# A change to a kernel

A Trainium2 kernel in raw Bass. Each change is traced through the code before it is run; then its result is given, and at the end why.

## The inputs

From the reference program:

~~~python
kernel_name = 'mk_conv_attn_hybrid_d2_conv_nchw256_r2_79b051'
~~~

The reference program's inputs, by name, type and shape:

~~~text
x: float32 [16, 128, 32, 32]
L0_conv_dw0_w: float32 [128, 1, 3, 3]
L0_conv_dw0_bn: float32 [4, 128]
L0_conv_ffn0_w1: float32 [256, 128]
L0_conv_ffn0_bn1: float32 [4, 256]
L0_conv_ffn0_w2: float32 [128, 256]
L0_conv_ffn0_bn2: float32 [4, 128]
L0_conv_qkv_w: float32 [4, 64, 32]
L0_conv_qkv_bn: float32 [4, 4, 64]
L0_conv_qdw_w: float32 [64, 1, 5, 5]
L0_conv_qdw_bn: float32 [4, 64]
L0_conv_attn_bias: float32 [4, 49]
L0_conv_proj_w: float32 [128, 128]
L0_conv_proj_bn: float32 [4, 128]
L0_conv_dw1_w: float32 [128, 1, 3, 3]
L0_conv_dw1_bn: float32 [4, 128]
L0_conv_ffn1_w1: float32 [256, 128]
L0_conv_ffn1_bn1: float32 [4, 256]
L0_conv_ffn1_w2: float32 [128, 256]
L0_conv_ffn1_bn2: float32 [4, 128]
L1_attn_ln_gamma: float32 [128]
L1_attn_ln_beta: float32 [128]
L1_attn_Wq: float32 [128, 128]
L1_attn_bq: float32 [128]
L1_attn_Wk: float32 [128, 128]
L1_attn_bk: float32 [128]
L1_attn_Wv: float32 [128, 128]
L1_attn_bv: float32 [128]
L1_attn_Wpos: float32 [128, 128]
L1_attn_u_bias: float32 [4, 32]
L1_attn_v_bias: float32 [4, 32]
L1_attn_Wout: float32 [128, 128]
L1_attn_bout: float32 [128]
L1_ffn_Wg: float32 [128, 8]
L1_ffn_bg: float32 [8]
L1_ffn_W1: float32 [8, 128, 512]
L1_ffn_b1: float32 [8, 512]
L1_ffn_W2: float32 [8, 512, 128]
L1_ffn_b2: float32 [8, 128]
~~~

## The kernel

This version passes the check below. Parts that the changes do not touch are left out, as marked.

~~~python
from contextlib import ExitStack
import numpy as np
import concourse.bass as bass
from concourse import mybir
F32 = mybir.dt.float32
F32R = mybir.dt.float32r
ALU = mybir.AluOpType
ACT = mybir.ActivationFunctionType
AX = mybir.AxisListType
C = 128
T = 1024
P = 128
TT = T // P
# ... lines 14 to 17 left out
class Chain:
    def __init__(self, sem, per):
        self.sem, self.per = sem, per
    def begin(self, eng, n):
        self.eng, self.base, self.k = eng, n * self.per, 0
    def step(self, instruction):
        instruction.then_inc(self.sem, 1)
        self.k += 1
        self.eng.wait_ge(self.sem, self.base + self.k)
    def end(self):
        assert self.k == self.per, (self.k, self.per)
# ... lines 29 to 36 left out
def moe_phase(nc, NB, x_dram, out_dram, wg, bg, w1, b1, w2, b2, ident_dram, lower_dram):
# ... lines 38 to 43 left out
    with ExitStack() as ctx:
# ... lines 45 to 89 left out
        turn = flat(turn_ps[:])
        turn_tiles = turn.rearrange("p (t c) -> p t c", t=TT)
# ... lines 92 to 104 left out
        x_loaded = [sem(f"x{k}_loaded") for k in range(2)]
# ... lines 106 to 109 left out
        def wait_rest(eng, n, g):
            q, m = divmod(g, MC)
            if m == MC - 1:
                eng.wait_ge(rest_by_vector, 2 * E * n + q + 1)
            else:
                eng.wait_ge(rest_by_pool, 2 * E * (MC - 1) * n + (MC - 1) * q + m + 1)
        def image_loop(eng, pieces, run):
            for at in sorted(pieces):
                pieces[at](0, 0, True)
            def ahead(n, k):
                return lambda at: pieces[at](n, k, False) if at in pieces else None
            run(0, 0, ahead(1, 1))
            if NB > 4:
                with eng.Fori(1, NB - 4, 2) as n:
                    run(n, 1, ahead(n + 1, 0))
                    run(n + 1, 0, ahead(n + 2, 1))
            if NB > 2:
                run(NB - 3, 1, ahead(NB - 2, 0))
                run(NB - 2, 0, ahead(NB - 1, 1))
            run(NB - 1, 1, lambda at: None)
        @block.sync
        def _(sp):
# ... lines 132 to 143 left out
            def load(n, k):
                sp.dma_start(x[k][:], x_dram[n]).then_inc(x_loaded[k], 16)
# ... lines 146 to 152 left out
            def run(n, k, ahead):
                more = not (isinstance(n, int) and n == NB - 1)
                if not (isinstance(n, int) and n == 0):
                    sp.wait_ge(stored, 16 * n)
                if not (isinstance(n, int) and n >= NB - 2):
# ... lines 158 to 169 left out
            image_loop(sp, {0: store_rows}, run)
            sp.wait_ge(stored, 16 * NB)
        @block.gpsimd
        def _(pool):
# ... lines 174 to 188 left out
            image_loop(pool, {15: powers}, run)
        @block.scalar
        def _(act):
# ... lines 192 to 194 left out
            def high(n, k, first):
                act.wait_ge(norm_turned, n + 1)
                act.activation(xnh[k][:], turn, ACT.Copy).then_inc(high_ready, 1)
            def gates(n, k, first):
                act.wait_ge(gates_turned, n + 1)
                act.activation(gateT[k][:], turn[0:E, :], ACT.Copy).then_inc(gateT_ready, 1)
            def run(n, k, ahead):
                for g in range(CHUNKS):
# ... lines 203 to 206 left out
                    elif not (isinstance(n, int) and n == 0):
# ... lines 208 to 215 left out
            image_loop(act, {10: square, 28: high, 44: weigh, 58: gates}, run)
        @block.vector
        def _(dve):
# ... lines 219 to 244 left out
            def low(n, k, first):
                dve.wait_ge(norm_turned, n + 1)
                dve.wait_ge(high_ready, n + 1)
                dve.tensor_tensor(xnl[k][:], turn, raw(xnh[k][:]), ALU.subtract).then_inc(low_ready, 1)
# ... lines 249 to 307 left out
            image_loop(dve, {8: centre, 14: variance, 19: normalise, 30: low, 40: gating, 48: gate_of_best}, run)
        @block.tensor
        def _(pe):
            def turn_x(n, k, first):
                pe.wait_ge(x_loaded[k], 8 * (n - k) + 16)
                if not first:
                    pe.wait_ge(gateT_ready, n)
                for t in range(TT):
                    last = pe.transpose(turn[:, t * P:(t + 1) * P], x[k][:, t * P:(t + 1) * P], ident[:])
                last.then_inc(x_turned, 1)
            def turn_norm(n, k, first):
                pe.wait_ge(normed, n + 1)
                for t in range(TT):
                    last = pe.transpose(turn[:, t * P:(t + 1) * P], xc[:, t, :], ident[:])
# ... lines 322 to 332 left out
            def turn_gates(n, k, first):
                pe.wait_ge(gates_ready, n + 1)
                for t in range(TT):
                    last = pe.transpose(turn[0:E, t * P:(t + 1) * P], logit[:, t, :], ident[:])
                last.then_inc(gates_turned, 1)
            def run(n, k, ahead):
                def biases():
                    pe.wait_ge(gateT_ready, n + 1)
                    for half in range(2):
                        part = slice(half * HALF, (half + 1) * HALF)
                        if not (isinstance(n, int) and n == 0):
# ... lines 344 to 375 left out
            image_loop(pe, {6: turn_x, 26: turn_norm, 38: logits, 56: turn_gates}, run)
# ... lines 377 to 385 left out
def attention_phase(nc, NB, x_dram, y_dram, gamma, beta, w_qkv, bq, bk, bv, u_bias, v_bias, pos_stack, pos_t,
                    w_out, b_out, ident_dram, rot_dram, keys_dram, masks_dram, heads_dram):
    SCALE = 1.0 / float(np.sqrt(C))
    with ExitStack() as ctx:
# ... lines 390 to 442 left out
        x_loaded, squared, var_ready, rstd_ready, normed = (
            sem(s) for s in ("x_loaded", "squared", "var_ready", "rstd_ready", "normed"))
# ... lines 445 to 457 left out
        before = {0: ["R0"], 1: ["R1"], 2: ["M1"], 3: ["M2"], 4: ["M3"], 5: ["M4"], 6: ["M6"], 7: ["X"]}
        after = {1: ["M0"], 5: ["M5"], 6: ["M7"]}
        image_items = {(0, 1): "V", (0, 3): "TX", (1, 0): "O", (1, 3): "TN", (2, 0): "Q", (2, 2): "K"}
        first_items = ["TX", "TN", "Q", "K", "R0", "R1"] + [f"M{i}" for i in range(TT)] + ["X"]
# ... lines 462 to 468 left out
        OF_NEXT_IMAGE = ("TX", "TN", "Q", "K")
        FIRST = len(first_items)
        def is_first(n):
            return isinstance(n, int) and n == 0
        def is_last(n):
            return isinstance(n, int) and n == NB - 1
        def number_of(n, name, h=None):
            ahead = order[:order.index((name, h))]
            if is_first(n):
                return FIRST + sum(other != "O" for other, _ in ahead)
            if is_last(n):
                ahead = [other for other in ahead if other[0] not in OF_NEXT_IMAGE]
            return FIRST - 1 + len(order) * n + len(ahead)
        def prepared_number(n, name):
            return first_items.index(name) if is_first(n) else number_of(n - 1, name)
        left_out = len(OF_NEXT_IMAGE) + 2 + TT + 1
        LAST_O = FIRST - 1 + len(order) * NB - left_out
        def image_loop(eng, prologue, step):
            for number, item in enumerate(first_items):
                prologue(item, number)
            def image(n):
                number = number_of(n, *order[0])
                for h in range(HEADS):
                    for i in range(STEPS):
                        placed = []
                        for names in (before[i], after.get(i, []) + ([image_items[h, i]] if (h, i) in image_items else [])):
                            numbered = []
                            for name in names:
                                by_head = name not in ("V", "O") + OF_NEXT_IMAGE
                                if is_last(n) and (name in OF_NEXT_IMAGE or (by_head and h == HEADS - 1)):
                                    continue
                                if is_first(n) and name == "O":
                                    continue
                                image_of = n - 1 if name == "O" else n + 1 if name in OF_NEXT_IMAGE or (by_head and h == HEADS - 1) else n
                                numbered.append((name, number, image_of, (h + 1) % HEADS))
                                number = number + 1
                            placed.append(numbered)
                        step(n, h, i, *placed)
            image(0)
            if NB > 2:
                with eng.Fori(1, NB - 1) as n:
                    image(n)
            image(NB - 1)
        @block.sync
        def _(sp):
# ... lines 514 to 532 left out
            sp.dma_start(x[:], x_dram[0]).then_inc(x_loaded, 16)
# ... lines 534 to 537 left out
            def image(n):
                if not is_last(n):
                    sp.wait_ge(scratch_filled, prepared_number(n, "TX") + 1)
                    sp.dma_start(x[:], x_dram[n + 1]).then_inc(x_loaded, 16)
                if not is_first(n):
                    sp.wait_ge(scores_done, HEADS * STEPS * n)
                    load_stack(HEADS - 1)
                    sp.wait_ge(scratch_read, number_of(n, "O") + 1)
                    sp.dma_start(y_dram[n - 1], y[:]).then_inc(stored, 16)
                    sp.wait_ge(stored, 16 * n)
                sp.dma_start(y[:], x_dram[n]).then_inc(y_loaded, 16)
                if not is_last(n):
                    sp.wait_ge(k_low, n + 2)
                    for h in range(HEADS - 1):
                        if h:
                            sp.wait_ge(scores_done, HEADS * STEPS * n + STEPS * (h + 1))
                        load_stack(h)
            image(0)
            if NB > 2:
                with sp.Fori(1, NB - 1) as n:
                    image(n)
            image(NB - 1)
# ... lines 560 to 563 left out
        def _(pool):
# ... lines 565 to 576 left out
            def prologue(item, number):
# ... lines 578 to 583 left out
            def step(n, h, i, before, after):
# ... lines 585 to 591 left out
                if not (is_first(n) and h == 0 and i == 0):
                    rest_of(J - 1, i - 1)
                if (h, i) == (0, 5) and not is_last(n):
                    rstd_of(n + 1)
            image_loop(pool, prologue, step)
            rest_of(HEADS * STEPS * NB - 1, STEPS - 1)
        @block.scalar
        def _(act):
# ... lines 600 to 602 left out
            def consume(item, number, image, head):
                if item in ("V", "TN", "Q", "K"):
                    act.wait_ge(scratch_filled, number + 1)
                if item == "V":
                    act.activation(vals[:, :, :, 0, :], values_in_scratch, ACT.Copy).then_inc(values_high, 1)
                elif item == "TN":
                    act.activation(z, scratch[:, 0:T], ACT.Identity, bias=vec[:, 1:2], scale=vec[:, 0:1]).then_inc(scratch_read, 1)
                elif item == "Q":
                    act.activation(qk[:], scratch[:, 0:T], ACT.Identity, bias=bias_q[:]).then_inc(scratch_read, 1)
                elif item == "K":
                    act.wait_ge(q_low, image + 1)
# ... lines 614 to 617 left out
            def prologue(item, number):
# ... lines 619 to 627 left out
            def take_sums(hh):
                act.wait_ge(sums_done, STEPS * hh + STEPS)
                if not is_first(hh):
# ... lines 631 to 633 left out
            def step(n, h, i, before, after):
                J = HEADS * STEPS * n + STEPS * h + i
                act.wait_ge(scores_done, J + 1)
                if not is_first(n) or STEPS * h + i >= 2:
# ... lines 638 to 641 left out
                if not (is_first(n) and h == 0 and i == 0):
                    high_of(J - 1, i - 1, early=is_first(n) and h == 0 and i < 3)
                for item in before:
                    consume(*item)
                if i == 1 and not (is_first(n) and h == 0):
# ... lines 647 to 649 left out
                if (h, i) == (0, 4) and not is_last(n):
                    square(n + 1)
            image_loop(act, prologue, step)
# ... lines 653 to 655 left out
        def _(dve):
# ... lines 657 to 684 left out
            def rotate(half, number, image, head):
                part = slice(half * HALF, (half + 1) * HALF)
                rot_chain.begin(dve, 2 * (HEADS * image + head) + half)
# ... lines 688 to 696 left out
            def consume(item, number, image, head):
                if item[0] == "R":
                    rotate(int(item[1]), number, image, head)
                elif item[0] == "M":
# ... lines 701 to 704 left out
                elif item == "TX":
                    norm_chain.begin(dve, image)
# ... lines 707 to 710 left out
                elif item == "X":
                    dve.wait_ge(scratch_filled, number + 1)
                    dve.tensor_copy(qs[3 * DH:3 * DH + 1, head, :], scratch[0:1, 0:T]).then_inc(scratch_read, 1)
                elif item == "V":
                    dve.wait_ge(values_high, image + 1)
                    dve.tensor_tensor(vals[:, :, :, 2, :], values_in_scratch, raw(vals[:, :, :, 0, :]), ALU.subtract).then_inc(scratch_read, 1)
                elif item == "O":
                    dve.wait_ge(scratch_filled, number + 1)
                    dve.wait_ge(y_loaded, 16 * image + 16)
# ... lines 720 to 733 left out
            def split_q(n):
                dve.wait_ge(scratch_read, prepared_number(n, "Q") + 1)
                if not is_first(n):
# ... lines 737 to 745 left out
            def divide_sums(hh, h, stage):
# ... lines 747 to 752 left out
                elif stage == 1:
                    context_chain.step(dve.tensor_copy(by_block[low, :, :], col_bcast(recip[low, :], DH)))
                    dve.transpose(recip_all[:], flat(by_block[low, :, :])).then_inc(turned_back, 1)
                elif stage == 2:
# ... lines 757 to 761 left out
            def prologue(item, number):
# ... lines 763 to 766 left out
                elif item == "TN":
                    split_z(0)
                elif item == "Q":
                    split_q(0)
                elif item == "K":
                    split_k(0)
            later = {(0, 5): variance, (0, 7): normalise, (1, 4): split_z, (2, 1): split_q, (2, 3): split_k}
            def step(n, h, i, before, after):
# ... lines 775 to 778 left out
                if 2 <= i < 6 and not (is_first(n) and h == 0):
                    divide_sums(HEADS * n + h - 1, (h - 1) % HEADS, i - 2)
                if (h, i) in later and not is_last(n):
                    later[h, i](n + 1)
            image_loop(dve, prologue, step)
# ... lines 784 to 787 left out
        def _(pe):
# ... lines 789 to 848 left out
            def fill(item, number, image, head):
                pe.wait_ge(scratch_read, number)
                if item == "TX":
                    pe.wait_ge(x_loaded, 16 * image + 16)
                    for t in range(TT):
                        last = pe.transpose(scratch[:, t * P:(t + 1) * P], x[:, t * P:(t + 1) * P], ident[:])
                elif item == "TN":
                    pe.wait_ge(normed, image + 1)
                    for t in range(TT):
                        last = pe.transpose(scratch[:, t * P:(t + 1) * P], xc[:, t, :], ident[:])
                elif item in ("Q", "K"):
                    pe.wait_ge(z_low, image + 1)
# ... lines 861 to 863 left out
                elif item == "V":
                    last = total_up(scratch, [(t * P, (t + 1) * P, b[:, t * P:(t + 1) * P], a[:, 2, :])
                                              for a, b in ((wh, zh), (wl, zh), (wh, zl)) for t in range(TT)])
                elif item[0] == "R":
                    part = slice(int(item[1]) * HALF, (int(item[1]) + 1) * HALF)
                    pe.wait_ge(stack_loaded[head], 96 * (image + 1))
                    last = total_up(scratch, [(s * HALF, (s + 1) * HALF, posw[:, head, s, :], qs[0:3 * DH, head, part])
                                              for s in range(2)])
                elif item[0] == "M":
                    if item == "M0":
                        pe.wait_ge(rot_chain.sem, 6 * (HEADS * image + head) + 3)
                    if item == "M3":
                        pe.wait_ge(rot_chain.sem, 6 * (HEADS * image + head) + 6)
                    last = maxima(head, int(item[1]))
                elif item == "X":
                    for t in range(TT):
                        last = pe.transpose(scratch[0:1, t * P:(t + 1) * P], neg_max[:, t:t + 1], ident[:])
                elif item == "O":
                    pe.wait_ge(context_ready, HEADS * (image + 1))
# ... lines 883 to 885 left out
            def sum_values(n, h, i):
                J = HEADS * STEPS * n + STEPS * h + i
                pe.wait_ge(weights_ready, J + 1)
                if i == 0:
                    if h == 0:
                        pe.wait_ge(scratch_read, number_of(n, "V") + 1)
                    if not (is_first(n) and h == 0):
# ... lines 893 to 899 left out
            def step(n, h, i, before, after):
                J = HEADS * STEPS * n + STEPS * h + i
                if not (is_first(n) and h == 0 and i == 0):
# ... lines 903 to 913 left out
                elif h:
                    sum_values(n, h - 1, STEPS - 2 + i)
                elif not is_first(n):
# ... lines 917 to 919 left out
            image_loop(pe, lambda item, number: fill(item, number, 0, 0), step)
# ... lines 921 to 923 left out
SIDE = 32
# ... lines 925 to 933 left out
BN = ("dw0", "ffn0_in0", "ffn0_in1", "ffn0_out", "q", "k_first", "k_second", "value", "qdw", "proj",
      "dw1", "ffn1_in0", "ffn1_in1", "ffn1_out")
AT_WINDOW_SCALE = 0.25
def conv_phase(nc, NB, x_dram, y_dram, bn_dram, taps_dram, qtaps_dram, ffn_in_dram, ffn_out_dram, qk_dram, v_dram,
               proj_dram, bias_dram, group_dram, ident_dram):
    with ExitStack() as ctx:
# ... lines 940 to 947 left out
        taps, qtaps = sb("taps", [P, 2, 9]), sb("qtaps", [P, 25])
# ... lines 949 to 955 left out
        xp = sb("xp", [P, SIDE + 2, SIDE + 2])
# ... lines 957 to 972 left out
        x3 = sb("x3", [P, SIDE + 2, SIDE + 2])
        x4 = sb("x4", [P, T])
        branch4 = sb("branch4", [P, T])
        y = sb("y", [P, T])
        zero = [xp[:], x2[:], x3[:], qp[:], q[:, SLOTS * QROW:], keys[0][:], keys[1][:], values[:], prob[:], gshift[:, 1:2]]
        ZEROED, LOADED = len(zero), 11 * 16
        NT = 4
        tile = [ctx.enter_context(nc.psum_tensor(f"conv_tile{r}", [P, 2 * HALF], F32)) for r in range(NT)]
        loaded, const_set, zeroed, root_ready, fold_step, folded = (
            sem(s) for s in ("loaded", "const_set", "zeroed", "root_ready", "fold_step", "folded"))
        tile_filled = [sem(f"tile{r}_filled") for r in range(NT)]
        tile_used = [sem(f"tile{r}_used") for r in range(NT)]
        x_loaded, moments_ready, gvar_ready, grstd_ready, xp_ready, x1_ready = (
            sem(s) for s in ("x_loaded", "moments_ready", "gvar_ready", "grstd_ready", "xp_ready", "x1_ready"))
        x2_ready, xw_ready, shifted, exps_ready = (
            sem(s) for s in ("x2_ready", "xw_ready", "shifted", "exps_ready"))
        x3_ready, x4_ready, xo_loaded, y_step, y_ready, stored = (
            sem(s) for s in ("x3_ready", "x4_ready", "xo_loaded", "y_step", "y_ready", "stored"))
        moment_chain = Chain(sem("moment_step"), 3)
        group_chain = Chain(sem("group_step"), 3)
        conv0_chain = Chain(sem("conv0_step"), 8)
        conv1_chain = Chain(sem("conv1_step"), 8)
# ... lines 995 to 1030 stand in the diff
            return j // 10 * HALF + j % 10 * WIN
        def col(t, name):
            k = BN.index(name)
            return t[:, k:k + 1]
        def image(t):
            return t[:].rearrange("p (r c) -> p r c", c=SIDE)
        @block.sync
        def _(sp):
            for to, of in ((ident[:], ident_dram), (group[:], group_dram), (bnp[:], bn_dram), (taps[:], taps_dram),
                           (qtaps[:], qtaps_dram), (w_in[:], ffn_in_dram), (w_out[:], ffn_out_dram), (w_qk[:], qk_dram),
# ... lines 1041 to 1053 stand in the diff
            image_loop(sp, lambda: None, turn, lambda: store(NB - 1))
            sp.wait_ge(stored, 16 * NB)
        def used(eng, where):
            eng.wait_ge(tile_used[where[0]], where[1] + 1)
# ... lines 1058 to 1064 stand in the diff
        def _(pool):
            pool.memset(minus_half[:], -0.5).then_inc(const_set, 1)
            pool.wait_ge(const_set, 1)
            pool.wait_ge(fold_step, 1)
            pool.tensor_tensor(root[:], root[:], minus_half[:], ALU.pow).then_inc(root_ready, 1)
            def group_root(n):
                pool.wait_ge(gvar_ready, n + 1)
                pool.tensor_tensor(grstd[:], gvar[:], minus_half[:, 0:1], ALU.pow).then_inc(grstd_ready, 1)
            def add_branch(n):
                used(pool, prepared(n, "F0c"))
                if not is_first(n):
                    pool.wait_ge(x3_ready, n)
                pool.tensor_tensor(x2[:, 0:SIDE, 0:SIDE], image(branch), image(x1), ALU.add).then_inc(x2_ready, 1)
            def add_last(n):
                used(pool, last_ffn(n, "F1c"))
                if not is_first(n):
                    pool.wait_ge(stored, 16 * n)
                pool.tensor_tensor(y[:], branch4[:], x4[:], ALU.add).then_inc(y_step, 1)
                pool.wait_ge(y_step, n + 1)
                pool.wait_ge(xo_loaded, 16 * n + 16)
# ... lines 1085 to 1099 stand in the diff
            act.wait_ge(loaded, LOADED)
            act.wait_ge(folded, 1)
            act.wait_ge(zeroed, ZEROED)
            def batch_norm(where, out, source, name, func=ACT.Identity, rows=slice(0, P), last=True):
                ins = act.activation(out, source, func, bias=col(shift, name)[rows, :], scale=col(scale, name)[rows, :])
                if last:
                    ins.then_inc(tile_used[where[0]], 1)
            def ffn(where, number, out):
                for j, item in enumerate("abc"):
                    at = where(f"F{number}{item}")
                    filled(act, at)
# ... lines 1111 to 1114 left out
            def ffn0(n):
                if not is_first(n):
                    act.wait_ge(x2_ready, n)
                ffn(lambda item: prepared(n, item), 0, branch)
            def ffn1(n):
                if not is_first(n):
                    act.wait_ge(y_step, n)
                ffn(lambda item: last_ffn(n, item), 1, branch4)
            def turn(n):
# ... lines 1124 to 1128 left out
                at = place(n, "Q")
# ... lines 1130 to 1134 left out
                for g in range(2):
                    at = place(n, f"K{g}")
# ... lines 1137 to 1141 left out
                            batch_norm(at, keys[g][rows, s:s + k, h, :], source, ("k_first", "k_second")[g], rows=rows,
                                       last=(h == HEADS - 1 and s > 0))
                act.wait_ge(shifted, n + 1)
                act.activation(prob[:, :, :, 0:WIN], score[:].rearrange("p s (h m) -> p s h m", h=HEADS), ACT.Exp).then_inc(exps_ready, 1)
                for v in range(2):
                    at = place(n, f"V{v}")
                    filled(act, at)
                    first, k = 16 * v, min(16, WINDOWS - 16 * v)
                    for low in range(2):
                        rows = slice(64 * low, 64 * low + WIN)
# ... lines 1152 to 1159 stand in the diff
                    filled(act, at)
                    act.activation(flat(probT[:, 8 * j:8 * j + k, :]), tile[at[0]][:, 0:k * P], ACT.Copy).then_inc(tile_used[at[0]], 1)
                for name, out, bn, func in (("A", mixed, "value", ACT.Relu), ("P", projected, "proj", ACT.Identity)):
                    for j, (first, k) in enumerate(((0, 20), (20, WINDOWS - 20))):
                        at = place(n, f"{name}{j}")
                        filled(act, at)
                        banks = [(w, min(10, k - w)) for w in range(0, k, 10)]
                        for w, kk in banks:
                            to = out[:, first + w:first + w + kk, :] if name == "P" else out[:, (first + w) * WIN:(first + w + kk) * WIN]
                            source = tile[at[0]][:, bank_cols(w):bank_cols(w) + kk * WIN]
# ... lines 1170 to 1177 stand in the diff
            for t in zero:
                dve.memset(t, 0.0).then_inc(zeroed, 1)
            dve.wait_ge(loaded, LOADED)
            dve.tensor_scalar(root[:], bnp[:, 3, :], EPS, None, ALU.add).then_inc(fold_step, 1)
            dve.wait_ge(root_ready, 1)
            dve.tensor_tensor(scale[:], bnp[:, 0, :], root[:], ALU.mult).then_inc(fold_step, 1)
            dve.wait_ge(fold_step, 2)
            dve.tensor_tensor(shift[:], bnp[:, 2, :], scale[:], ALU.mult).then_inc(fold_step, 1)
            dve.wait_ge(fold_step, 3)
            dve.tensor_tensor(shift[:], bnp[:, 1, :], shift[:], ALU.subtract).then_inc(fold_step, 1)
            for j, name in enumerate(("dw0", "dw1")):
                dve.tensor_scalar(taps[:, j, :], taps[:, j, :], col(scale, name), None, ALU.mult).then_inc(fold_step, 1)
            dve.wait_ge(fold_step, 6)
            dve.tensor_scalar(taps[:, :, 4:5], taps[:, :, 4:5], 1.0, None, ALU.add).then_inc(fold_step, 1)
# ... lines 1192 to 1197 left out
            def convolve(chain, n, out, source, weights, taps_a_side, rows, width, bn, ready):
                chain.begin(dve, n)
                steps = [(dy, dx) for dy in range(taps_a_side) for dx in range(taps_a_side)]
                if ready is None:
                    steps = steps[:chain.per]
                for j, (dy, dx) in enumerate(steps):
                    shifted_in = source[:, dy:dy + rows, dx:dx + width]
                    tap = weights[:, j:j + 1]
                    if j == 0:
                        ins = dve.tensor_scalar(out, shifted_in, tap, col(shift, bn), ALU.mult, ALU.add)
                    else:
                        ins = dve.scalar_tensor_tensor(out, shifted_in, tap, out, ALU.mult, ALU.add)
                    if ready is not None and j == len(steps) - 1:
                        ins.then_inc(ready, 1)
                    else:
                        chain.step(ins)
                chain.end()
            def moments_of(n):
                moment_chain.begin(dve, n)
                dve.wait_ge(x_loaded, 16 * n + 16)
                for c in range(2):
                    ins = dve.bn_stats(stats[:, c, :], x[:, c * HALF:(c + 1) * HALF])
                moment_chain.step(ins)
                quarters = flat(stats[:]).rearrange("p (q k) -> p q k", k=3)
                means, deviations = quarters[:, :, 1], quarters[:, :, 2]
                moment_chain.step(dve.tensor_tensor(squares[:], means, means, ALU.mult))
                moment_chain.step(dve.scalar_tensor_tensor(squares[:], deviations, 4.0 / T, squares[:], ALU.mult, ALU.add))
                moment_chain.end()
                dve.tensor_reduce(parts[:, 0:1], means, AX.X, ALU.add)
                dve.tensor_reduce(parts[:, 1:2], squares[:], AX.X, ALU.add).then_inc(moments_ready, 1)
            def group_moments(n):
                group_chain.begin(dve, n)
                at = prepared(n, "G")
                filled(dve, at)
                dve.tensor_copy(gm[:], tile[at[0]][:, 0:2]).then_inc(tile_used[at[0]], 1)
                used(dve, at)
                group_chain.step(dve.tensor_tensor(gsq[:, 0:1], gm[:, 0:1], gm[:, 0:1], ALU.mult))
                group_chain.step(dve.tensor_tensor(gsq[:, 1:2], gm[:, 1:2], gsq[:, 0:1], ALU.subtract))
                dve.tensor_scalar(gvar[:], gsq[:, 1:2], EPS, None, ALU.add).then_inc(gvar_ready, 1)
            def group_norm(n):
                dve.wait_ge(grstd_ready, n + 1)
                group_chain.step(dve.scalar_tensor_tensor(gshift[:, 0:1], gm[:, 0:1], -1.0, grstd[:], ALU.mult, ALU.mult))
                group_chain.end()
                dve.tensor_scalar(xp[:, 1:SIDE + 1, 1:SIDE + 1], image(x), grstd[:], gshift[:, 0:1], ALU.mult, ALU.add).then_inc(xp_ready, 1)
            def first_convolution(n):
                dve.wait_ge(xp_ready, n + 1)
# ... lines 1244 to 1252 stand in the diff
                for j in range(4):
                    at = place(n, f"C{j}")
# ... lines 1255 to 1262 stand in the diff
                    filled(dve, at)
                    k = min(4, SLOTS - 4 * j)
                    for s in range(0, k, 2):
                        kk = min(2, k - s)
                        source = tile[at[0]][:, s // 2 * HALF:s // 2 * HALF + kk * HEADS * WIN].rearrange("p (s m) -> p s m", s=kk)
                        ins = dve.scalar_tensor_tensor(score[:, 4 * j + s:4 * j + s + kk, :], source, AT_WINDOW_SCALE,
                                                       bias[:].unsqueeze(1).to_broadcast([P, kk, HEADS * WIN]), ALU.mult, ALU.add)
                    ins.then_inc(tile_used[at[0]], 1)
                for j in range(4):
                    used(dve, place(n, f"S{j}"))
# ... lines 1273 to 1288 stand in the diff
                    k = min(WS, SIDE - row * WS)
                    for first, windows, width in ((0, NW - 1, WS), (NW - 1, 1, SIDE - (NW - 1) * WS)):
                        def cut(t, border):
                            part = t[:, border + row * WS:border + row * WS + k, border + first * WS:border + first * WS + windows * width]
                            return part.rearrange("p r (w c) -> p r w c", w=windows)
                        w = row * NW + first
# ... lines 1295 to 1310 stand in the diff
            pe.wait_ge(zeroed, ZEROED)
            def begin(where):
                pe.wait_ge(tile_used[where[0]], where[1])
                return tile[where[0]]
            def ffn(where, number, source):
                for j in range(2):
                    at = where(f"F{number}{'ab'[j]}")
                    to = begin(at)
                    for c in (0, HALF):
                        last = pe.matmul(to[:, c:c + HALF], w_in[:, number, j * C:(j + 1) * C], source[:, c:c + HALF], start=True, stop=True)
# ... lines 1321 to 1323 left out
                for j in range(2):
                    used(pe, where(f"F{number}{'ab'[j]}"))
# ... lines 1326 to 1329 left out
            def moments_mean(n):
                at = prepared(n, "G")
                to = begin(at)
                pe.wait_ge(moments_ready, n + 1)
                pe.matmul(to[:, 0:2], group[:], parts[:], start=True, stop=True).then_inc(tile_filled[at[0]], 1)
            def ffn0(n):
                pe.wait_ge(x1_ready, n + 1)
                ffn(lambda item: prepared(n, item), 0, x1)
            def ffn1(n):
                pe.wait_ge(x4_ready, n + 1)
                ffn(lambda item: last_ffn(n, item), 1, x4)
            def by_windows(to, products):
                begun = set()
                for w, first, count, slot in products:
                    while count:
                        k = min(count, 10 - slot % 10)
                        last = pe.matmul(to[:, bank_cols(slot):bank_cols(slot) + k * WIN], w, flat(xw[:, first:first + k, :]),
                                         start=slot // 10 not in begun, stop=True, skip_group_check=True)
                        begun.add(slot // 10)
                        first, slot, count = first + k, slot + k, count - k
# ... lines 1350 to 1355 stand in the diff
                at = place(n, "Q")
                last = by_windows(begin(at), [(w_qk[:, 0, :], 0, SLOTS, 0), (w_qk[:, 1, :], SLOTS, WINDOWS - SLOTS, 0)])
                last.then_inc(tile_filled[at[0]], 1)
                for g in range(2):
                    at = place(n, f"K{g}")
                    first = SLOTS * g
                    last = by_windows(begin(at), [(w_qk[:, 2 + g, :], first, min(SLOTS, WINDOWS - first), 0)])
                    last.then_inc(tile_filled[at[0]], 1)
                used(pe, place(n, "Q"))
                for j in range(4):
                    at = place(n, f"C{j}")
                    to = begin(at)
                    rows, end = 4 * j * PITCH, min(4 * j + 4, SLOTS) * PITCH
                    for t in range(QTAPS_PE):
                        dy, dx = divmod(25 - QTAPS_PE + t, 5)
# ... lines 1371 to 1378 stand in the diff
                    at = place(n, f"S{j}")
                    to = begin(at)
                    for c in {0: (0, 1), 1: (2,), 2: (3,), 3: ()}[j]:
                        used(pe, place(n, f"C{c}"))
                    for s in range(min(4, SLOTS - 4 * j)):
                        slot = 4 * j + s
                        c = s // 2 * HALF + s % 2 * HEADS * WIN
                        for g in range(2):
                            last = pe.matmul(to[64 * g:64 * g + 64, c:c + HEADS * WIN], q[:, slot * QROW:slot * QROW + 64],
                                             keys[g][:, slot, :, :].rearrange("p h m -> p (h m)"), start=True, stop=True)
                    last.then_inc(tile_filled[at[0]], 1)
                for v in range(2):
                    at = place(n, f"V{v}")
                    to = begin(at)
                    for j in range(min(16, WINDOWS - 16 * v)):
# ... lines 1394 to 1401 stand in the diff
                    to = begin(at)
                    for t in range(min(8, 2 * SLOTS - 8 * j)):
                        slot, pair = divmod(8 * j + t, 2)
                        last = pe.transpose(to[:, t * P:(t + 1) * P], prob[:, slot, 2 * pair:2 * pair + 2, :].rearrange("p h m -> p (h m)"), ident[:])
                    last.then_inc(tile_filled[at[0]], 1)
                for v in range(2):
                    used(pe, place(n, f"V{v}"))
                for j in range(4):
                    used(pe, place(n, f"T{j}"))
                for j, (first, k) in enumerate(((0, 20), (20, WINDOWS - 20))):
                    at = place(n, f"A{j}")
                    to = begin(at)
                    for w in range(k):
                        group_of, slot = divmod(first + w, SLOTS)
                        for pair in range(2):
                            last = pe.matmul(to[64 * pair:64 * pair + 64, bank_cols(w):bank_cols(w) + WIN], values[:, first + w, pair, :],
                                             probT[:, 2 * slot + pair, 64 * group_of:64 * group_of + WIN], start=True, stop=True)
                    last.then_inc(tile_filled[at[0]], 1)
                for j, (first, k) in enumerate(((0, 20), (20, WINDOWS - 20))):
                    at = place(n, f"P{j}")
                    to = begin(at)
                    used(pe, place(n, f"A{j}"))
                    for w in range(0, k, 10):
                        kk = min(10, k - w)
# ... lines 1426 to 1433 stand in the diff
    place = np.arange(T)[None, :]
    odd = (np.arange(C) % 2)[:, None]
    angle = (T - 1 - place) * rate
    rot = np.stack([np.cos(angle), np.sin(angle) * (2 * odd - 1)])
    keys = np.stack([np.where(odd, np.cos(m * rate), np.sin(m * rate)) for m in (place, place - T)])
    one, other = np.arange(P)[:, None], np.arange(BAND)[None, :]
    by_key = other - 2 - one
    by_query = one - other
    masks = [np.where(keep, 0.0, NEG) for d in (by_key, by_query) for keep in (d >= 0, d <= -2, d == -1)]
    masks = np.stack(masks, 1).reshape(P, 6 * BAND)
# ... lines 1444 to 1451 left out
def window_bias(attn_bias):
    places = [(r, c) for r in range(WS) for c in range(WS)]
    offsets = {}
    index = np.array([[offsets.setdefault((abs(a - c), abs(b - d)), len(offsets)) for c, d in places] for a, b in places])
    out = np.zeros((2, 64, HEADS, WIN), np.float32)
    out[:, :WIN] = attn_bias[:, index].transpose(1, 0, 2)
    return out.reshape(P, HEADS * WIN)
def conv_layout(v):
# ... lines 1460 to 1477 left out
    def put(name, params, at=slice(0, C)):
        bn[at, :, BN.index(name)] = params.T
    for name, key in (("dw0", "dw0_bn"), ("ffn0_out", "ffn0_bn2"), ("proj", "proj_bn"), ("dw1", "dw1_bn"), ("ffn1_out", "ffn1_bn2")):
# ... lines 1481 to 1494 left out
    taps = np.stack([get("dw0_w").reshape(C, 9), get("dw1_w").reshape(C, 9)], 1)
# ... lines 1496 to 1498 left out
    return dict(bn=bn, taps=taps, qtaps=qtaps, ffn_in=ffn_in, ffn_out=ffn_out, qk=qk, value=value.reshape(C, 2, 64),
                proj=get("proj_w").T, window_bias=window_bias(get("attn_bias")), group=group)
def program(nc, NB, a, out):
    after_conv = nc.dram_tensor("after_conv", [NB, C, T], F32, kind="Internal").ap()
    after_attention = nc.dram_tensor("after_attention", [NB, C, T], F32, kind="Internal").ap()
    conv_phase(nc, NB, a["x"], after_conv, a["bn"], a["taps"], a["qtaps"], a["ffn_in"], a["ffn_out"], a["qk"], a["value"],
# ... lines 1505 to 1513 left out
    NB = v["x"].shape[0]
# ... lines 1515 to 1533 left out
~~~

## The check

Each version is built for the chip and then run in the instruction-level simulator with its race detector on. The run must end, and the outputs must be finite and agree with the reference within bounds. A version can fail by a data race, a semaphore race, a deadlock, NaN or inf, wrong values, a read of memory that it has not written, or a refusal by the build. The simulator fills memory that was never written with NaN and refuses most reads of bytes that still belong to an earlier tile. The race detector takes semaphore waits and drains, with what follows from them, as order. Queue order serves between TensorE's matmuls and transposes, except in the row-tile case below; on another engine it does not order a compute instruction's write after an earlier compute instruction's read, whatever the distance. It also counts as data races, when nothing orders them, two engines on one PSUM bank and 32-partition quadrant, reads included; two matmuls from different row tiles of one tiling mode into one bank and quadrant; and two Pool instructions in which different Q7 cores both read or both write the same 16 partitions, the cores being counted from each operand's start partition. A wait on an engine's compute instruction covers its earlier compute instructions. Most reads of SBUF or PSUM bytes last written under another tensor's name are refused, padding included.

## Change 1, to the kernel above

~~~diff
--- before.py
+++ after.py
@@ -995,36 +995,42 @@
         qconv_chain = Chain(sem("qconv_step"), 25 - QTAPS_PE)
         softmax_chain = Chain(sem("softmax_step"), 4)
         block = ctx.enter_context(nc.Block())
-        first_items = ["G", "F0a", "F0b", "F0c"]
+        first_items = ["G", "G1", "F0a", "F0b", "F0c"]
+        F0, F1 = ["F0a", "F0b", "F0c"], ["F1a", "F1b", "F1c"]
         main_items = (["Q", "K0", "K1"] + [f"C{j}" for j in range(4)] + ["G"] + [f"S{j}" for j in range(4)] + ["V0", "V1"]
-                      + ["F1a", "F1b", "F1c"]
-                      + [f"T{j}" for j in range(4)] + ["A0", "A1", "P0", "P1", "F0a", "F0b", "F0c"])
-        FIRST, F1 = len(first_items), ("F1a", "F1b", "F1c")
-        NEXT = ("G", "F0a", "F0b", "F0c")
-        assert len(main_items) % NT == 0 and FIRST % NT == 0
+                      + F0 + [f"T{j}" for j in range(4)] + ["A0", "A1", "P0", "P1"] + F1)
+        FIRST = len(first_items)
+        assert len(main_items) % NT == 0
         def is_first(n):
             return isinstance(n, int) and n == 0
         def is_last(n):
             return isinstance(n, int) and n == NB - 1
+        def has_after_next(n):
+            return not (isinstance(n, int) and n >= NB - 2)
         def items_of(n):
-            return [m for m in main_items if not (is_first(n) and m in F1) and not (is_last(n) and m in NEXT)]
+            left_out = (F1 if is_first(n) else []) + (F0 if is_last(n) else []) + ([] if has_after_next(n) else ["G"])
+            return [m for m in main_items if m not in left_out]
         def place(n, item):
             if n is None:
                 at, whole = first_items.index(item), 0
+            elif is_last(n):
+                at, whole = FIRST + sum(len(items_of(m)) for m in range(n)) + items_of(n).index(item), 0
             else:
                 skipped = 0 if is_first(n) else len(F1)
                 at, whole = FIRST - skipped + items_of(n).index(item), len(main_items) // NT * n
             return at % NT, whole + at // NT
-        LAST_F1 = FIRST - len(F1) + len(main_items) * (NB - 1) + len(items_of(NB - 1))
+        LAST_F1 = FIRST + sum(len(items_of(m)) for m in range(NB))
         def last_place(item):
             at = LAST_F1 + F1.index(item)
             return at % NT, at // NT
         def image_loop(eng, prologue, turn, epilogue):
             prologue()
             turn(0)
+            if NB > 3:
+                with eng.Fori(1, NB - 2) as n:
+                    turn(n)
             if NB > 2:
-                with eng.Fori(1, NB - 1) as n:
-                    turn(n)
+                turn(NB - 2)
             turn(NB - 1)
             epilogue()
         def bank_cols(j):
@@ -1041,13 +1047,15 @@
                            (w_v[:], v_dram), (w_proj[:], proj_dram), (bias[:], bias_dram)):
                 sp.dma_start(to, of).then_inc(loaded, 16)
             sp.dma_start(x[:], x_dram[0]).then_inc(x_loaded, 16)
+            sp.wait_ge(xp_ready, 1)
+            sp.dma_start(x[:], x_dram[1]).then_inc(x_loaded, 16)
             def store(n):
                 sp.wait_ge(y_ready, n + 1)
                 sp.dma_start(y_dram[n], y[:]).then_inc(stored, 16)
             def turn(n):
-                if not is_last(n):
-                    sp.wait_ge(xp_ready, n + 1)
-                    sp.dma_start(x[:], x_dram[n + 1]).then_inc(x_loaded, 16)
+                if has_after_next(n):
+                    sp.wait_ge(xp_ready, n + 2)
+                    sp.dma_start(x[:], x_dram[n + 2]).then_inc(x_loaded, 16)
                 if not is_first(n):
                     store(n - 1)
                 sp.dma_start(xo[:], x_dram[n]).then_inc(xo_loaded, 16)
@@ -1058,7 +1066,9 @@
         def filled(eng, where):
             eng.wait_ge(tile_filled[where[0]], where[1] + 1)
         def prepared(n, item):
-            return place(None, item) if is_first(n) else place(n - 1, item)
+            if item == "G" and isinstance(n, int) and n < 2:
+                return place(None, ("G", "G1")[n])
+            return place(None, item) if is_first(n) else place(n - (2 if item == "G" else 1), item)
         def last_ffn(n, item):
             return last_place(item) if is_last(n) else place(n + 1, item)
         @block.gpsimd
@@ -1085,15 +1095,16 @@
                 pool.tensor_tensor(y[:], y[:], xo[:], ALU.add).then_inc(y_ready, 1)
             def prologue():
                 group_root(0)
+                group_root(1)
                 pool.wait_ge(zeroed, ZEROED)
                 add_branch(0)
             def turn(n):
+                if has_after_next(n):
+                    group_root(n + 2)
                 if not is_last(n):
-                    group_root(n + 1)
+                    add_branch(n + 1)
                 if not is_first(n):
                     add_last(n - 1)
-                if not is_last(n):
-                    add_branch(n + 1)
             image_loop(pool, prologue, turn, lambda: add_last(NB - 1))
         @block.scalar
         def _(act):
@@ -1152,8 +1163,8 @@
                         source = tile[at[0]][rows, 0:k * 64].rearrange("p (w a d) -> p w a d", w=k, a=2)
                         ins = act.activation(values[rows, first:first + k, :, low * DH:(low + 1) * DH], source, ACT.Copy)
                     ins.then_inc(tile_used[at[0]], 1)
-                if not is_first(n):
-                    ffn1(n - 1)
+                if not is_last(n):
+                    ffn0(n + 1)
                 for j in range(4):
                     at = place(n, f"T{j}")
                     k = min(8, 2 * SLOTS - 8 * j)
@@ -1170,8 +1181,8 @@
                             if name == "P":
                                 to = flat(to)
                             batch_norm(at, to, source, bn, func, last=(w == banks[-1][0]))
-                if not is_last(n):
-                    ffn0(n + 1)
+                if not is_first(n):
+                    ffn1(n - 1)
             image_loop(act, lambda: ffn0(0), turn, lambda: ffn1(NB - 1))
         @block.vector
         def _(dve):
@@ -1244,9 +1255,16 @@
                 if not is_first(n):
                     dve.wait_ge(x2_ready, n)
                 convolve(conv0_chain, n, image(x1), xp, taps[:, 0, :], 3, SIDE, SIDE, "dw0", x1_ready)
+            def last_convolution(n):
+                dve.wait_ge(x3_ready, n + 1)
+                if isinstance(n, int) and n:
+                    dve.wait_ge(y_step, n)
+                convolve(conv1_chain, n, image(x4), x3, taps[:, 1, :], 3, SIDE, SIDE, "dw1", x4_ready)
             def turn(n):
                 if not is_last(n):
-                    moments_of(n + 1)
+                    first_convolution(n + 1)
+                if has_after_next(n):
+                    moments_of(n + 2)
                 used(dve, place(n, "Q"))
                 convolve(qconv_chain, n, q[:, 0:SLOTS * QROW].rearrange("p (r c) -> p r c", c=WS), qp, qtaps[:], 5,
                          SLOTS * PITCH, WS, "qdw", None)
@@ -1255,8 +1273,8 @@
                     filled(dve, at)
                     part = slice(4 * j * QROW, min(4 * j + 4, SLOTS) * QROW)
                     dve.tensor_tensor(q[:, part], q[:, part], tile[at[0]][:, 0:part.stop - part.start], ALU.add).then_inc(tile_used[at[0]], 1)
-                if not is_last(n):
-                    group_moments(n + 1)
+                if has_after_next(n):
+                    group_moments(n + 2)
                 softmax_chain.begin(dve, n)
                 for j in range(4):
                     at = place(n, f"S{j}")
@@ -1273,16 +1291,17 @@
                 by_head = score[:].rearrange("p s (h m) -> p (s h) m", h=HEADS)
                 softmax_chain.step(dve.tensor_reduce(most[:], by_head, AX.X, ALU.max))
                 dve.tensor_tensor(by_head, by_head, col_bcast(most[:], WIN), ALU.subtract).then_inc(shifted, 1)
-                if not is_last(n):
-                    group_norm(n + 1)
+                if has_after_next(n):
+                    group_norm(n + 2)
                 dve.wait_ge(exps_ready, n + 1)
                 weights = prob[:].rearrange("p s h m -> p (s h) m")[:, :, 0:WIN]
                 softmax_chain.step(dve.tensor_reduce(total[:], weights, AX.X, ALU.add))
                 softmax_chain.step(dve.reciprocal(recip[:], total[:]))
                 softmax_chain.step(dve.tensor_tensor(weights, weights, col_bcast(recip[:], WIN), ALU.mult))
                 softmax_chain.end()
-                if not is_last(n):
-                    first_convolution(n + 1)
+                if not is_first(n):
+                    last_convolution(n - 1)
+                    dve.wait_ge(x4_ready, n)
                 for j in range(2):
                     used(dve, place(n, f"P{j}"))
                 for row in range(NW):
@@ -1295,16 +1314,15 @@
                         add = projected[:, w:w + windows, :].rearrange("p w (r c) -> p r w c", r=WS)[:, 0:k, :, 0:width]
                         ins = dve.tensor_tensor(cut(x3, 1), cut(x2, 0), add, ALU.add)
                 ins.then_inc(x3_ready, 1)
-                dve.wait_ge(x3_ready, n + 1)
-                if not is_first(n):
-                    dve.wait_ge(y_step, n)
-                convolve(conv1_chain, n, image(x4), x3, taps[:, 1, :], 3, SIDE, SIDE, "dw1", x4_ready)
             def prologue():
                 moments_of(0)
                 group_moments(0)
                 group_norm(0)
                 first_convolution(0)
-            image_loop(dve, prologue, turn, lambda: None)
+                moments_of(1)
+                group_moments(1)
+                group_norm(1)
+            image_loop(dve, prologue, turn, lambda: last_convolution(NB - 1))
         @block.tensor
         def _(pe):
             pe.wait_ge(loaded, LOADED)
@@ -1350,6 +1368,7 @@
                 return last
             def prologue():
                 moments_mean(0)
+                moments_mean(1)
                 ffn0(0)
             def turn(n):
                 pe.wait_ge(xw_ready, n + 1)
@@ -1371,8 +1390,8 @@
                         last = pe.matmul(to[:, 0:(end - rows) * WS], tap_products[:, t, :], qp[:, rows + dy:end + dy, dx:dx + WS],
                                          start=(t == 0), stop=(t == QTAPS_PE - 1))
                     last.then_inc(tile_filled[at[0]], 1)
-                if not is_last(n):
-                    moments_mean(n + 1)
+                if has_after_next(n):
+                    moments_mean(n + 2)
                 for g in range(2):
                     used(pe, place(n, f"K{g}"))
                 for j in range(4):
@@ -1394,8 +1413,8 @@
                         for low in range(2):
                             last = pe.matmul(to[64 * low:64 * low + WIN, 64 * j:64 * j + 64], xw[:, 16 * v + j, :], w_v[:, low, :], start=True, stop=True)
                     last.then_inc(tile_filled[at[0]], 1)
-                if not is_first(n):
-                    ffn1(n - 1)
+                if not is_last(n):
+                    ffn0(n + 1)
                 pe.wait_ge(softmax_chain.sem, 4 * n + 4)
                 for j in range(4):
                     at = place(n, f"T{j}")
@@ -1404,8 +1423,6 @@
                         slot, pair = divmod(8 * j + t, 2)
                         last = pe.transpose(to[:, t * P:(t + 1) * P], prob[:, slot, 2 * pair:2 * pair + 2, :].rearrange("p h m -> p (h m)"), ident[:])
                     last.then_inc(tile_filled[at[0]], 1)
-                for v in range(2):
-                    used(pe, place(n, f"V{v}"))
                 for j in range(4):
                     used(pe, place(n, f"T{j}"))
                 for j, (first, k) in enumerate(((0, 20), (20, WINDOWS - 20))):
@@ -1426,8 +1443,8 @@
                         last = pe.matmul(to[:, bank_cols(w):bank_cols(w) + kk * WIN], w_proj[:],
                                          mixed[:, (first + w) * WIN:(first + w + kk) * WIN], start=True, stop=True)
                     last.then_inc(tile_filled[at[0]], 1)
-                if not is_last(n):
-                    ffn0(n + 1)
+                if not is_first(n):
+                    ffn1(n - 1)
             image_loop(pe, prologue, turn, lambda: ffn1(NB - 1))
 def tables():
     rate = np.repeat(np.exp(np.arange(0, C, 2) * (-np.log(10000.0) / C)), 2)[:, None]
~~~

### Trace

1. The hunks in order.
- Items: `first_items` gains "G1", so FIRST is 5. F0 and F1 swap places in `main_items`. `items_of`, `place` and `LAST_F1` are rewritten, which moves the PSUM `tile` slots and the `tile_filled`/`tile_used` counts.
- `image_loop` peels turn NB-2.
- SP loads `x` two images ahead (`xp_ready`, `x_loaded`).
- `prepared` looks G up two turns back.
- Pool: `group_root(1)` in the prologue; the turn runs `group_root(n+2)`, `add_branch(n+1)`, `add_last(n-1)`.
- ACT and PE: `ffn0(n+1)` and `ffn1(n-1)` swap.
- DVE: `first_convolution(n+1)` opens the turn, group work runs for n+2, and conv1 becomes `last_convolution(n-1)`.
- PE: `moments_mean(1)` joins the prologue, and the waits on V0 and V1 are removed.

2. Slot numbers. `main_items` has 3+4+1+4+2+3+4+4+3 = 28 items.
- Turn 0 has 25 items at positions 5..29.
- Turn n≥1 starts at 5-3+28n, which is 30 for n=1.
- Turn NB-2 drops G, and `items_of(n).index` absorbs that.
- The last turn starts at 5+25+28(NB-3)+27, and `LAST_F1` follows on.
- `prepared(NB-1,"G")` is `place(NB-3,"G")`, which still holds G.
- With a register n≥2, turn n-2 is at least 0. Inside the loop G is only asked for n+2, which gives `place(n)` with n≥1. F0 gives `place(n)`.
- Pool's `add_last(n-1)` gives `place(n,"F1c")`. At the integer n=NB-1 it uses the last-turn branch, where F1 is present.
The numbering is contiguous.

3. Prologue. Slots are G (0,0), G1 (1,0), F0a (2,0), F0b (3,0), F0c (0,1). DVE runs image 0 through `first_convolution(0)`, raising `xp_ready` to 1, so SP loads x[1] and `moments_of(1)` proceeds. PE's `moments_mean(1)` waits for `moments_ready` 2, which needs nothing from `ffn0(0)`. `parts` is rewritten after `filled(dve, G)`, so PE's read is over. `group_norm(1)` rewrites `xp` after `first_convolution(0)`. Its chain waits cover eight taps, but the ninth carries only `x1_ready`. The `moment_chain.step` waits in between fall on later DVE instructions and cover it.

4. Removed V waits. The A matmuls read `values`, written by ACT's V copies. ACT's T copies come later in its stream, and `used(pe, place(n, f"T{j}"))` remains. A wait on an engine's compute instruction covers its earlier compute instructions, so this closes.

5. `last_convolution` guards its wait with `if isinstance(n, int) and n:`. Inside `Fori`, n-1 is a register expression, so `dve.wait_ge(y_step, n)` is not emitted. The question is whether conv1(m) writing `x4` is ordered after Pool's `add_last(m-1)` read `tensor_tensor(y[:], branch4[:], x4[:])`. Conv1(m) runs late in DVE turn m+1. `add_last(m-1)` runs at the end of Pool turn m. Pool turn m+1 begins with `group_root(m+3)`, and DVE in turn m+1 runs `group_norm(m+3)`, which waits `grstd_ready` ≥ m+4 before `last_convolution(m)`. That Pool increment comes after `pool.wait_ge(y_step, n + 1)` in `add_last(m-1)`. Loop turns 1..NB-3 all have an after-next image, so the order holds. The peeled turns pass integers and keep the wait. PE's `ffn1(m-1)` read of `x4` also precedes `add_last(m-1)` through `used(pool, F1c)`.

6. `x1`. `first_convolution(n+1)` at the turn's start waits `x2_ready` ≥ n+1, that is `add_branch(n)`, which read `x1` after F0c of image n. Both readers are covered. `add_branch(n)` ran in Pool turn n-1, waiting `x3_ready` ≥ n-1, raised at the end of DVE turn n-2. No cycle forms.

7. `x2` is a single buffer. `add_branch(n+1)` runs in Pool turn n and waits `used(F0c of n+1)` and `x3_ready` ≥ n+1. The count n+1 is raised by DVE's `cut(x3, 1), cut(x2, 0)` adds at the end of turn n, so `x2` of image n is read before it is overwritten. The window gather that raises `xw_ready` sits in left-out lines and cannot be checked.

8. A cycle through Pool order is the next suspicion. In turn n Pool waits for `x3_ready` n+1, then runs `add_last(n-1)`, which needs F1c of turn n.
- PE's `ffn1(n-1)` needs `x4_ready` n, raised in DVE turn n before the x3 adds.
- ACT's `ffn1(n-1)` waits `y_step` ≥ n-1, from `add_last(n-2)` in Pool turn n-1. That is satisfiable.
- DVE's x3 adds need P0 and P1 of turn n, which precede F1 on PE and ACT.
- ACT's `ffn0(n+1)` waits `x2_ready` n+1, from Pool turn n-1.
- `group_root(n+2)` comes after `add_last(n-2)`, which needs ACT's end of turn n-1 and `stored` 16(n-2). Neither needs DVE turn n.
None of these closes a cycle.

9. SP turn n waits `xp_ready` n+2, raised in DVE turn n, loads x, then `store(n-1)` waits `y_ready` n from `add_last(n-1)`, then loads `xo` for image n. `add_last(n-1)` needs `xo_loaded` 16n, from SP turn n-1. The `xo` overwrite follows `y_ready`. At most one `x` DMA is in flight, since each waits on `xp_ready` of the previous image. DVE's `moments_of(n+2)` in turn n waits `x_loaded` ≥ 16(n+2)+16. The load of x[n+2] is issued in SP turn n only after `xp_ready` ≥ n+2.

10. The counts of step 9 in numbers. `group_norm(k)` raises `xp_ready` to k+1, so the prologue leaves it at 2 after `group_norm(1)`. SP turn 0 waits for 2, so it passes and loads x[2]; `moments_of(2)` waits 48 and gets it. `group_norm(2)` in DVE turn 0 gives 3, which releases SP turn 1. The value n+2 is therefore raised in DVE turn n-1, correcting step 9, and there is no deadlock.

11. `xp`. `group_norm(n+2)` overwrites it after `first_convolution(n+1)` in the same turn, with chain waits between. In turn n+1 `first_convolution(n+2)` waits `xp_ready` n+3. `gvar` and `grstd` pass between DVE and Pool through `gvar_ready`/`grstd_ready`, and the `group_chain` bases rise in image order.

12. `x3`. Conv1(n-1) reads it, then `dve.wait_ge(x4_ready, n)` orders the turn's x3 writes after the last tap. The epilogue waits `x3_ready` NB and `y_step` NB-1. The last turn's DVE work starts with `used(Q)`; earlier DVE reads of `q` are left to waits that the change does not touch.

13. Slot reuse. G's consumer is DVE and its slot returns four items later at S3. `begin` waits on the same tile's previous user, and each engine consumes items in list order. PE's F0 in turn n needs `x1_ready` n+2, raised at the start of DVE turn n. `hidden` sharing between the two FFNs lies in left-out lines; PE's matmuls of F0c complete before ACT's later `filled` waits, which orders them.

14. No fault follows from the printed lines. The riskiest access is conv1's write of `x4` inside the loop without the `y_step` wait, closed by `dve.wait_ge(grstd_ready, n + 1)` behind Pool's `pool.wait_ge(y_step, n + 1)`. The forecast is a pass, with a data race as the remaining risk.

Verdict before the run: it passes the check (chance of passing: 66 in 100).

### Result

The version passed the check.

## Why change 1 passed

A near version failed with a data race:

~~~text
RaceCondition: Single-core race (core 0)
WRITE(conv_x3) without proper synchronization with prior op READ(conv_x3) which is DVE instruction #174, but this WRITE is only synchronized with DVE instructions through #173.
[cut]
~~~

From that version to this one:

~~~diff
--- before.py
+++ after.py
@@ -1302,4 +1302,5 @@
                 if not is_first(n):
                     last_convolution(n - 1)
+                    dve.wait_ge(x4_ready, n)
                 for j in range(2):
                     used(dve, place(n, f"P{j}"))
@@ -1423,6 +1424,4 @@
                         last = pe.transpose(to[:, t * P:(t + 1) * P], prob[:, slot, 2 * pair:2 * pair + 2, :].rearrange("p h m -> p (h m)"), ident[:])
                     last.then_inc(tile_filled[at[0]], 1)
-                for v in range(2):
-                    used(pe, place(n, f"V{v}"))
                 for j in range(4):
                     used(pe, place(n, f"T{j}"))
~~~

The change moves conv1 into `last_convolution(n - 1)`, so VectorE now reads `x3` and, a few instructions later in the same turn, overwrites it with `tensor_tensor(cut(x3, 1), cut(x2, 0), add, ALU.add)`. In the kernel above, the write came first and `dve.wait_ge(x3_ready, n + 1)` guarded the read.

The deciding rule comes from the check: off TensorE, queue order does not order a compute instruction's write after an earlier compute instruction's read, and a wait on an engine's compute instruction covers its earlier compute instructions. In `convolve`, `chain.step` waits on eight taps, while the ninth only does `then_inc(ready, 1)`. The waits that follow, `used(dve, place(n, f"P{j}"))`, are met by ScalarE, whose P work does not depend on `x4_ready` n; `ffn1(n - 1)` comes after it.

`dve.wait_ge(x4_ready, n)` closes this, since conv1 of image n-1 raises that count to n. The near version lacks the line. Its message has the write of `conv_x3` synchronized through #173 but not with read #174. One missing instruction fits: #174 is likely the ninth tap and #173 the eighth. The Trainium skill, "VectorE: DVE Perf Modes", measures stale data for same-engine read-after-write; for this write-after-read it does not say, and a chip run is not run.

The trace in hindsight. The forecast was right. Step 12 named the deciding line, though step 14 ranked the `x4` write in the loop as riskiest. Step 6 is false in "waiting `x3_ready` ≥ n-1, raised at the end of DVE turn n-2": `add_branch(n)` waits `x3_ready` ≥ n, raised at the end of DVE turn n-1, the count that step 7 uses; that still precedes `first_convolution(n + 1)` in turn n, so no cycle forms. Step 8 holds, though it omits that `group_root(n + 2)` itself waits `gvar_ready` ≥ n+3, raised in DVE turn n before `group_norm(n + 2)`. Step 9's "`xp_ready` n+2, raised in DVE turn n" is false: turn n-1 raises it, as step 10 corrected. Steps 7 and 13 (`hidden`) rested on left-out lines. The simulator pass settles those doubts and step 5's missing `y_step` wait for the check.

To carry over. When a raw Bass change moves a reader ahead of a writer of the same buffer on VectorE, check that a semaphore wait or an explicit drain covers the reader's last instruction. A helper such as `convolve` leaves its final step on `ready` with no wait of its own.
